# A change to a kernel

A Trainium2 kernel in raw Bass. Each change is traced through the code before it is run; then its result is given, and at the end why.

## The inputs

From the reference program:

~~~python
kernel_name = 'mk_lm_tower_d1_tok_ids2048_r4_e46c6d'
~~~

The reference program's inputs, by name, type and shape:

~~~text
x: int32 [16, 256]
L0_tok_emb_table: float32 [128, 512]
L0_tok_norm_weight: float32 [512]
L0_tok_proj_weight: float32 [512, 512]
L0_attn_Wq: float32 [512, 512]
L0_attn_Wk: float32 [512, 512]
L0_attn_Wv: float32 [512, 512]
L0_attn_Wo: float32 [512, 512]
L0_attn_gamma: float32 [32]
L0_attn_beta: float32 [32]
L0_ffn_SU_ug: float32 [512]
L0_ffn_SU_dp: float32 [2048]
L0_ffn_Wscale_ug: float32 [4096]
L0_ffn_Wscale_dp: float32 [512]
L0_ffn_W_up: float32 [2048, 512]
L0_ffn_W_gate: float32 [2048, 512]
L0_ffn_W_down: float32 [512, 2048]
~~~

## The kernel

This version passes the check below. Parts that the changes do not touch are left out, as marked.

~~~python
from contextlib import ExitStack
import concourse.bass as bass
from concourse import mybir
ALU = mybir.AluOpType
ACT = mybir.ActivationFunctionType
AX = mybir.AxisListType
F32 = mybir.dt.float32
F16 = mybir.dt.float16
I32 = mybir.dt.int32
U32 = mybir.dt.uint32
P = 128
SLOTS = 32
# ... lines 13 to 15 left out
TINY = 1e-30
EXPONENT = 0x7F800000
RING = 3
# ... lines 19 to 22 left out
WO_SQUARES_AT = (4, 5, 6, 7)
# ... lines 24 to 37 stand in the diff
SLOTS0 = 18
def units_before(s):
    return [UNIT_AT.index(s)] if s in UNIT_AT else []
def units_beside(s):
    return [TURNED + 2 * s, TURNED + 2 * s + 1] if s < UNITS_BESIDE else []
def down_squares(s):
    first = sum(DOWN_SQUARES[:s])
# ... lines 45 to 52 stand in the diff
          w_up, w_gate, w_down, c_square, c_half, c_column, out):
    VOCAB, D = emb.shape
    BATCH, SEQ = x.shape
    DH = gamma.shape[0]
    H = D // DH
    INTER = w_up.shape[0]
    DC = D // P
    FT = INTER // P
    T = 512
    NB = BATCH * SEQ // T
    QUADS = H // 4
    GROUPS = 2 * INTER // 512
    UNITS = GROUPS * DC
# ... lines 66 to 68 left out
    x_rows = x.rearrange("(n s) t -> n (s t)", s=2)
    x_cols = x.rearrange("(n s) (c p) -> n p (s c)", s=2, p=P)
    out_rows = out.rearrange("(n s) (c p) d -> n (s c) p d", s=2, p=P)
# ... lines 72 to 76 left out
    with ctx:
        def sb(name, shape, dt=F32):
            return ctx.enter_context(nc.sbuf_tensor(name, shape, dt))
# ... lines 80 to 85 stand in the diff
        val = sb("val", [P, 2, H, DH + 1], F16)
        wo_t = sb("wo_t", [P, 2, DC, D], F16)
        c16 = sb("c16", [P, 640], F16)
        ident16, cum0, cum1 = c16[:, 0:128], c16[:, 128:384], c16[:, 384:512]
        iota_row = c16[:, 512:640]
# ... lines 91 to 93 left out
        eps_col, iota_col = ccol[:, 0:2], ccol[:, 2:3]
        hid = sb("hid", [P, 2, FT, T], F16)
        xT = sb("xT", [P, 2, DC, T], F16)
        h1 = sb("h1", [P, 2, 4, D])
        oT = sb("oT", [P, QUADS, 2, T], F16)
        prod = sb("prod", [P, 2, T])
# ... lines 100 to 109 stand in the diff
        sg = sb("sg", [P, T])
        x16 = sg[:, :].bitcast(F16).rearrange("p (l d) -> p l d", l=2)
        a32 = sb("a32", [P, T])
        h_row = sb("h_row", [P, D])
        o_out = [a32, a32, a32, h_row]
# ... lines 115 to 131 left out
        HID = [words(hid[:, i // 2, 8 * (i % 2):8 * (i % 2) + 8, :].rearrange("p a b -> p (a b)")) for i in range(4)]
        GU = [words(wgu[:, n, :, :, :, :].rearrange("p a b c d -> p (a b c d)")) for n in range(GROUPS)]
        WD = [words(wd[:, i, :, :, :, :].rearrange("p q a b c -> p (q a b c)")) for i in range(DC)]
        OT, XT = [words(t[:, :, :, :].rearrange("p a b c -> p (a b c)")) for t in (oT, xT)]
# ... lines 136 to 141 left out
        qk2, ones = XT[:, 0:1024], late[:, 1664:1792]
# ... lines 143 to 150 left out
        p16_odd = hid[:, 0, 0:8, :].rearrange("p (l j) t -> p l j t", l=2)
        ident, hada = late[:, 1536:1664], late[:, 1664:1792]
        ss, rn, rnp, inv = [late[:, 1792 + 32 * i:1824 + 32 * i] for i in range(4)]
        eb, eb2, ssd, st4, red, ssw = [late[:, 1920 + 16 * i:1936 + 16 * i] for i in range(6)]
        banks = [ctx.enter_context(nc.psum_tensor(f"bank{i}", [P, 512], F32)) for i in range(8)]
        GATE, UP = banks[0:2], banks[2:4]
        Y = banks[0:4]
        PICK = banks[4:6]
# ... lines 159 to 167 stand in the diff
        names = """c_land e_land nw_land p_land w_land0 w_land1 w_land2 w_land3 par_land h_stored
        gu_land0 gu_land1 gu_land2 gu_land3 gu_land4 gu_land5 gu_land6 gu_land7 d_land0 d_land1 d_land2 d_land3
# ... lines 170 to 173 left out
        feat_ready score_ready a_sq a_hi a_lo v_hi v_lo wo_hi wo_lo wo_scale wo_sum
        wv_sq wv_ss wv_diag wo_sq pow_asked pow_given qk_turned qk_copied
# ... lines 176 to 181 stand in the diff
        flip_ready xc_done xhada_ready xThi_done xT_done
        gate_ready up_ready silu_done a_done ah_done al_done y_ready y_done y_last_done""".split()
        S = {n: sem(n) for n in names}
# ... lines 185 to 188 left out
        def unit_raw(x):
            if x < UNITS:
# ... lines 191 to 209 stand in the diff
            if x < TURNED:
                return S["st_lo"], x + 1
            return turning(x), 16 * ((x - TURNED) // RING + 1)
# ... lines 213 to 219 stand in the diff
        block = ctx.enter_context(nc.Block())
        @block.sync
        def _(sp):
# ... lines 223 to 248 left out
            sp.wait_ge(S["qk_ready"], 1)
# ... lines 250 to 259 stand in the diff
                nc.sync.dma_start(ids_c[:, :], x_cols[n, :, :]).then_inc(S["idc_land"], 16)
            def unit_turn(x):
                if x < UNITS:
                    sp.wait_ge(S["st_low"], x - TURNED + 1)
                else:
                    sp.wait_ge(S["st_lo"], x - UNITS + TURNED + 1)
                nc.sync.dma_start_transpose(unit_home(x), stage_of(x).rearrange("p l d -> p (l d)"))\
                    .then_inc(turning(x), 16)
            def o_turn(n, q):
                if q == 0:
                    sp.wait_ge(S["wo_ready"], 4 * n)
                sp.wait_ge(S["ol_done"], QUADS * n + q + 1)
                nc.sync.dma_start_transpose(oT[:, q, :, :].rearrange("p l (m t) -> p (l m) t", t=P),
                                            o16.rearrange("p l d -> p (l d)")).then_inc(S["oT_land"], 16)
            def x_turn(n, m):
                sp.wait_ge(S["xl_done"], 4 * n + m + 1)
# ... lines 276 to 309 stand in the diff
        def _(pool):
# ... lines 311 to 350 left out
            def product(n, h):
                if h < H:
                    pool.wait_ge(S["ph_done"], H * n + h + 1)
                    pair_of_head = p_pair(n, h)
# ... lines 355 to 360 stand in the diff
                    q = sums_at.index(s)
                    pool.wait_ge(S["oh_done"], QUADS * n + q + 1)
# ... lines 363 to 376 left out
            def feed(b, s):
                if s < FT:
                    pool.wait_ge(S["ah_done"], FT * b + s + 1)
                    nc.gpsimd.tensor_tensor(hid[:, 1, s, :], a32[:, :], hid[:, 0, s, :], ALU.subtract)\
                        .then_inc(S["al_done"], 1)
            def row_power(m):
                pool.wait_ge(S["ve_done"], m + 1)
# ... lines 384 to 389 stand in the diff
                if s == 10:
# ... lines 391 to 398 left out
            def pair(b, s):
                if s:
                    product(b + 1, s)
                feed(b, s)
                if s == 0:
# ... lines 404 to 409 stand in the diff
                product(1, s)
                attend(1, s)
                if s == BOUND_BESIDE + 1:
# ... lines 413 to 420 stand in the diff
        @block.vector
        def _(dve):
# ... lines 423 to 449 left out
            def unit_low(x):
# ... lines 451 to 456 left out
                else:
                    nc.vector.scalar_tensor_tensor(stage_of(x)[:, 1, :], unit_raw(x), unit_scale(x), stage_of(x)[:, 0, :],
# ... lines 459 to 466 stand in the diff
                link(nc.vector.tensor_tensor(v[:, :, 1, :], v[:, :, 0, :], v[:, :, 1, :], ALU.subtract))
                nc.vector.scalar_tensor_tensor(v[:, :, 0, :], v[:, :, 0, :], 2.0, v[:, :, 1, :], ALU.mult, ALU.subtract)\
# ... lines 469 to 481 stand in the diff
                e, e2 = eb[:, c], eb2[:, c]
# ... lines 483 to 504 left out
            def fit_scale():
# ... lines 506 to 512 left out
                link(nc.vector.tensor_tensor(gl[:, 12:13], gl[:, 12:13], gl[:, 8:9], ALU.mult))
# ... lines 514 to 530 stand in the diff
            dve.wait_ge(S["hada16_ready"], 1)
            link(nc.vector.memset(ones, 1.0))
# ... lines 533 to 618 left out
# ... lines 619 to 631 stand in the diff
                for k in range(2):
                    z = HEADS[k][:, :, DH:DH + 1].rearrange("p (m h) a -> p m (h a)", m=2)
                    last = nc.vector.tensor_tensor(zr[:, 2 * k:2 * k + 2, :], z,
# ... lines 635 to 651 left out
            def xT_low(n, m):
                dve.wait_ge(S["xThi_done"], 4 * n + m + 1)
                c = slice(m * P, (m + 1) * P)
                nc.vector.tensor_tensor(xT[:, 1, :, c], PICK[1][:, :].rearrange("p (k t) -> p k t", t=P), xT[:, 0, :, c],
                                        ALU.subtract).then_inc(S["xT_done"], 1)
            def row_of(n, m):
                return h1[:, n % 2, m, :] if isinstance(n, int) else h1[:, bass.ds(n % 2, 1), m, :].rearrange("p a d -> p (a d)")
            def row_sum(n, m):
                i = 4 * n + m
# ... lines 661 to 666 stand in the diff
# ... lines 667 to 697 left out
            def tail():
                for m in range(4):
# ... lines 700 to 713 left out
                    if m == 3:
# ... lines 715 to 720 stand in the diff
                if s < FT:
                    i = FT * b + s
                    dve.wait_ge(S["silu_done"], i + 1)
                    dve.wait_ge(S["up_ready"], i + 1)
                    if s:
                        dve.wait_ge(S["al_done"], i)
                    nc.vector.scalar_tensor_tensor(a32[:, :], bank[:, :], kap[:, s:s + 1], sg[:, :],
                                                   ALU.mult, ALU.mult).then_inc(S["a_done"], 1)
            def finish(b, m):
                i = 4 * b + m
                dve.wait_ge(S["y_ready"], i + 1)
                if m:
                    dve.wait_ge(S["stored"], 16 * i)
                nc.vector.scalar_tensor_tensor(o_out[m][:, :], Y[m][:, :], k_d,
                                               h1[:, bass.ds(b % 2, 1), m, :].rearrange("p a d -> p (a d)"),
                                               ALU.mult, ALU.add).then_inc(S["y_done" if m < 3 else "y_last_done"], 1)
            att_low(0)
            att_low(1)
            for s in range(SLOTS0):
# ... lines 740 to 757 left out
                if s == 9:
# ... lines 759 to 782 stand in the diff
                    bound_low(1)
# ... lines 784 to 787 left out
                if s == FIT_BESIDE + 1:
                    bound_low(2)
                if s == FIT_BESIDE + 2:
# ... lines 791 to 797 stand in the diff
# ... lines 798 to 813 left out
        def _(act):
            squares = {}
            def square_sum(dst, src, name, unused=sg[:, :], **kw):
                if squares:
                    act.wait_ge(S[squares["last"]], squares[squares["last"]])
                squares[name] = squares.get(name, 0) + 1
                squares["last"] = name
                out = unused if len(src.shape) == 2 else unused.rearrange("p (k d) -> p k d", d=src.shape[2])
                nc.scalar.activation(out, src, ACT.Square, accum_out=dst, **kw).then_inc(S[name], 1)
            def copy(dst, src, **kw):
                return nc.scalar.activation(dst, src, ACT.Copy, **kw)
            def gu_square(n, i):
# ... lines 826 to 829 left out
                square_sum(ss[:, column(n) + i:column(n) + i + 1], raw[n][:, i, :], "gu_ss",
                           unused=sg[:, :] if n < 4 else HID[1][:, 0:512])
            def down_square(j, i):
# ... lines 833 to 839 stand in the diff
                    act.wait_ge(S["turned"], x + 1)
                    copy(wgu[:, n, i, 0, :, :].rearrange("p k f -> p (k f)"), TURN[x % 3][:, :]).then_inc(S["st_hi"], 1)
# ... lines 842 to 846 left out
                if x < UNITS:
                    act.wait_ge(S["gu_scaled"], x // 8 + 1)
                    copy(unit_raw(x), unit_raw(x), scale=unit_scale(x)).then_inc(S["st_scaled"], 1)
# ... lines 850 to 856 stand in the diff
# ... lines 857 to 910 left out
            def product(n, s):
                if s == 0 and not first(n):
                    act.wait_ge(S["count_ready"], n + 1)
                    act.wait_ge(S["p_done"], H * n)
                    copy(cnt[:, :], COUNT[:, :]).then_inc(S["count_copied"], 1)
# ... lines 916 to 923 stand in the diff
            def head_high(n, q):
                act.wait_ge(S["o_done"], QUADS * n + q + 1)
                if not first(n) and not (isinstance(n, int) and q == 0):
                    act.wait_ge(S["oT_land"], 16 * (QUADS * (n - 1) + q))
# ... lines 928 to 972 left out
            def down_unit(v):
# ... lines 974 to 981 stand in the diff
                    i = FT * b + s
                    act.wait_ge(S["gate_ready"], i + 1)
# ... lines 984 to 989 stand in the diff
# ... lines 990 to 1005 left out
# ... lines 1006 to 1027 stand in the diff
                for s in range(SLOTS):
# ... lines 1029 to 1041 left out
        def _(pe):
# ... lines 1043 to 1050 left out
            def split_mm(dst, w, v, first, final):
                mm(dst, w[0], v[0], start=first, stop=False)
                mm(dst, w[0], v[1], start=False, stop=False)
                return mm(dst, w[1], v[0], start=False, stop=final)
# ... lines 1055 to 1061 left out
            def unit_turn(x):
                n, i = unit_place(x)
                ring_wait(x)
                pe.wait_ge(S["st_diag"], x + 1)
                turn(TURN[x % 3], lambda k: raw[n][:, i, k * P:(k + 1) * P], lambda k: unit_diag[x % 4], S["turned"])
            def wo_turn(k):
                ring_wait(TURNED + k)
# ... lines 1069 to 1082 stand in the diff
            def small_unit(u):
# ... lines 1084 to 1114 left out
            for i in range(2):
                pe.wait_ge(S["t_copied"], 8 + 4 * i)
                for k in range(DC):
                    last = mm(QKV[i][:, :], xTf[:, k * P:(k + 1) * P], small_t[1 + i][:, k, :],
                              start=(k == 0), stop=(k == DC - 1))
                last.then_inc(S["qk_ready"], 1)
# ... lines 1121 to 1128 stand in the diff
            count(0, COUNT0)
# ... lines 1130 to 1149 left out
            def wo_sum():
                pe.wait_ge(S["prm_copied"], 1)
                pe.wait_ge(S["wo_scale"], 1)
                mm(SUMS[:, 0:2], ones, st4[:, 4:6], start=True, stop=True).then_inc(S["wo_sum"], 1)
            def attend(n, s):
                if s == 0 and not first(n):
# ... lines 1156 to 1171 stand in the diff
                if s in heads_at:
                    q = heads_at.index(s)
                    pe.wait_ge(S["pl_done"], H * n + 4 * q + 4)
# ... lines 1175 to 1214 left out
            def x_mix(n, m):
# ... lines 1216 to 1219 left out
# ... lines 1220 to 1225 stand in the diff
                if m == 0 and first(n):
                    pe.wait_ge(S["oT_done"], QUADS)
# ... lines 1228 to 1248 left out
            def feed_half(s, half, bank, done):
                n, i = 2 * (s // 4) + half, s % 4
                for k in range(DC):
# ... lines 1252 to 1257 stand in the diff
                    pe.wait_ge(S["al_done"], FT * b + 4 * part + 4)
                    if part == 0:
                        pe.wait_ge(S["silu_done"], FT * b + FT - 1)
# ... lines 1261 to 1282 stand in the diff
            for s in range(SLOTS0):
# ... lines 1284 to 1290 left out
                if s in WO_UNIT_AT:
# ... lines 1292 to 1334 stand in the diff
        "L0_attn_Wo", "L0_attn_gamma", "L0_attn_beta", "L0_ffn_SU_ug", "L0_ffn_SU_dp", "L0_ffn_Wscale_ug",
# ... lines 1336 to 1345 left out
    half = np.concatenate([ident, causal[:P], causal[P:, P:], np.tile(np.arange(P), (P, 1))], axis=1)
# ... lines 1347 to 1365 left out
~~~

## The check

Each version is built for the chip and then run in the instruction-level simulator with its race detector on. The run must end, and the outputs must be finite and agree with the reference within bounds. A version can fail by a data race, a semaphore race, a deadlock, NaN or inf, wrong values, a read of memory that it has not written, or a refusal by the build. The simulator fills memory that was never written with NaN and refuses most reads of bytes that still belong to an earlier tile. The race detector takes semaphore waits and drains, with what follows from them, as order. Queue order serves between TensorE's matmuls and transposes, except in the row-tile case below; on another engine it does not order a compute instruction's write after an earlier compute instruction's read, whatever the distance. It also counts as data races, when nothing orders them, two engines on one PSUM bank and 32-partition quadrant, reads included; two matmuls from different row tiles of one tiling mode into one bank and quadrant; and two Pool instructions in which different Q7 cores both read or both write the same 16 partitions, the cores being counted from each operand's start partition. A wait on an engine's compute instruction covers its earlier compute instructions. Most reads of SBUF or PSUM bytes last written under another tensor's name are refused, padding included.

## Change 1, to the kernel above

~~~diff
--- before.py
+++ after.py
@@ -24,14 +24,22 @@
 WO_UNIT_AT = (13, 14, 15, 16)
 DOWN_SQUARES = (3, 3, 3, 3, 2, 2)
 BOUND_BESIDE, FIT_BESIDE = 1, 6
-MIX_BESIDE = (2, 2, 3, 3, 4, 4, 5, 5, 6, 6, 7, 7, 8, 8, 9, 9)
-SPLIT_BESIDE = (10, 10, 10, 11, 11, 11, 12, 12, 12, 13, 13, 13, 14, 14, 14, 15)
+MIXED_BEFORE = 4
+MIX_BESIDE = (2, 3, 4, 5, 6, 7, 8, 8, 9, 10, 11, 12)
+SPLIT_BESIDE = (9, 10, 11, 13, 13, 13, 14, 14, 14, 15, 15, 15, 16, 16, 17, 18)
+HADA_BESIDE = (10, 11, 12, 14, 14, 15, 15, 16, 16, 17, 18, 18, 19, 20, 21, 22)
 DOWN_ORDER = (3, 2, 0, 1)
 SUMS_AT = (4, 8, 12, 15)
 ROWS_AT = (17, 19, 21, 23)
 WO_AT = (18, 20, 22, 24)
 X_LOW_AT = (20, 22, 24, 26)
 X_MIX_AT = (23, 25, 27, 29)
+FETCH_AT = {0: ((1, 0), (1, 1)), 1: ((1, 2), (1, 3)), 3: ((2, 0), (2, 1)), 4: ((2, 2), (2, 3)),
+            7: ((3, 0), (3, 1)), 8: ((3, 2), (3, 3))}
+NEXT_AT = (12, 14, 18, 25)
+NEXT_AT0 = (11, 13, 15, 17)
+P_TURN_AT = {0: ((1, 0), (1, 1)), 1: ((1, 2), (1, 3)), 5: ((2, 0), (2, 1), (2, 2), (2, 3)),
+             9: ((3, 0), (3, 1), (3, 2), (3, 3))}
 HEADS_AT0 = (4, 8, 12, 16)
 O_AT0 = (5, 9, 13, 16)
 O_FLIP_AT0 = (6, 10, 14, 17)
@@ -45,8 +53,12 @@
     return range(first, first + DOWN_SQUARES[s]) if s < len(DOWN_SQUARES) else ()
 def down_splits(s):
     return [v for v in range(16) if SPLIT_BESIDE[v] == s]
-def down_third(s, i):
-    return down_splits(s - 1)[i:i + 1]
+def down_hadas(s):
+    return [v for v in range(16) if HADA_BESIDE[v] == s]
+def fetched(n, q, m):
+    if q == 0:
+        return 0, 4 * (n - 1) + m
+    return 1 + m, 3 * (n - 1) + q - 1
 def first(n):
     return isinstance(n, int) and n == 0
 def tower(nc, x, emb, norm_w, proj_w, wq, wk, wv, wo, gamma, beta, su_ug, su_dp, wsc_ug, wsc_dp,
@@ -80,6 +92,7 @@
         def sem(name):
             return ctx.enter_context(nc.semaphore(name))
         h_table = nc.dram_tensor("h_table", [VOCAB, D], F32, kind="Internal").ap()
+        att_tables = [nc.dram_tensor(f"att_table{q}", [VOCAB, 8 * P], F16, kind="Internal").ap() for q in range(QUADS)]
         wgu = sb("wgu", [P, GROUPS, 4, 2, DC, P], F16)
         wd = sb("wd", [P, DC, FT // 4, 2, 4, P], F16)
         att = sb("att", [P, 2, H, P], F16)
@@ -100,10 +113,16 @@
         x_mid = prod[:, 0, :]
         xn16 = prod[:, 1, :].bitcast(F16)
         p16 = sb("p16", [P, 2, 4, T], F16)
-        onehot = p16[:, 1, 3, :].rearrange("p (c v) -> p c v", c=4)
+        onehot0 = p16[:, 1, 3, :].rearrange("p (c v) -> p c v", c=4)
         cnt = sb("cnt", [P, T])
         onehotT = sb("onehotT", [P, T], F16)
+        onehot = onehotT[:, :].rearrange("p (c v) -> p c v", c=4)
+        p_even = att[:, :, :, :].rearrange("p l h v -> p (l h v)").rearrange("p (l j t) -> p l j t", l=2, j=4)
+        PB = [p_even, p16]
         ids_b = sb("ids_b", [P, T], I32)
+        stages = [ids_b[:, :].bitcast(F16)]
+        stages += [hid[:, l, f:f + 2, :].rearrange("p a b -> p (a b)") for f in (FT - 2, FT - 4) for l in range(2)]
+        ids_p = sb("ids_p", [P, 4], I32)
         ids_c = sb("ids_c", [P, 4], I32)
         ids_f = sb("ids_f", [P, 4])
         wide = sb("wide", [P, D])
@@ -159,9 +178,10 @@
         COUNT = banks[7]
         HEADS = [banks[6 + i][:, 0:8 * (DH + 1)].rearrange("p (i d) -> p i d", d=DH + 1) for i in range(2)]
         WOUT = banks[6:8]
-        GATE0, UP0, D_HADA = [banks[0], banks[1]] * 4 + [banks[0]] * 8, banks[2], [banks[3], banks[1]]
+        D_HADA = banks[4:6]
         COUNT0 = banks[2]
         SUMS = banks[3]
+        BOUND = [banks[3], banks[4], banks[4]]
         TURN_SMALL = [banks[4], banks[5], banks[0], banks[1]] * 3 + [banks[0], banks[3]] * 2
         TURN = banks[0:3]
         VT, PROJ, QKV, QK_TURN, SCORE = banks[6], banks[7], [banks[7], banks[6], banks[1]], banks[4:6], banks[4:8]
@@ -176,6 +196,7 @@
         gu_ss gu_rn gu_pow gu_scaled turned st_diag st_scaled st_hi st_lo st_low turn_land0 turn_land1 turn_land2
         d_ss d_mix sc_ready bound_asked bound_sum bound_low bound_pow bound_done
         d_hada d_hi d_lo oT_land xn_land
+        tab_stored idp_land pg_land0 pg_land1 pg_land2 pg_land3 pg_land4 pt_land0 pt_land1 pt_land2 pt_land3 pt_land4 ps_done
         onehotT_ready onehot_ready count_ready count_copied picked p_done ph_done pl_done
         heads_ready den_done rden_done o_done oh_done ol_done o_flipped oT_done
         wo_ready h1_done bn_done mv_done ve_done rstd_done xs_done xa_done xm_done xh_done xl_done
@@ -191,19 +212,19 @@
                 n, i = unit_place(x)
                 return raw[n][:, i, :]
             v = x - UNITS
-            return WD[DOWN_ORDER[v // 4]][:, 512 * (v % 4):512 * (v % 4) + 512]
+            return WD[DOWN_ORDER[v % 4]][:, 512 * (v // 4):512 * (v // 4) + 512]
         def unit_scale(x):
             if x < UNITS:
                 n, i = unit_place(x)
                 return rn[:, column(n) + i:column(n) + i + 1]
-            dt = DOWN_ORDER[(x - UNITS) // 4]
+            dt = DOWN_ORDER[(x - UNITS) % 4]
             return wsd_s[:, dt:dt + 1]
         def unit_home(x):
             if x < UNITS:
                 n, i = unit_place(x)
                 return wgu[:, n, i, :, :, :].rearrange("p l k f -> p (l k) f")
             v = x - UNITS
-            return wd[:, DOWN_ORDER[v // 4], v % 4, :, :, :].rearrange("p l f d -> p (l f) d")
+            return wd[:, DOWN_ORDER[v % 4], v // 4, :, :, :].rearrange("p l f d -> p (l f) d")
         def turning(x):
             return S[f"turn_land{(x - TURNED) % RING}"]
         def landed(x):
@@ -213,7 +234,9 @@
         def stage_of(x):
             return stage[(x - TURNED) % RING]
         def p_pair(n, h):
-            return p16_odd if first(n) and h // 4 % 2 else p16
+            if first(n):
+                return p16_odd if h // 4 % 2 else p16
+            return PB[h // 4 % 2]
         def pair_columns(v, g):
             return v[:, :].rearrange("p (w c) -> p w c", w=2)[:, :, 4 * g:4 * g + 4]
         ctx.enter_context(nc.allow_non_contiguous_dma(reason="short columns"))
@@ -250,10 +273,26 @@
             down_load(0)
             sp.wait_ge(S["qk_ready"], 2)
             down_load(1)
-            def load_ids_rows(n):
+            def store_tables():
+                sp.wait_ge(S["a_lo"], 4)
+                for q in range(QUADS):
+                    nc.sync.dma_start(att_tables[q].rearrange("t (l h v) -> t l h v", l=2, v=P),
+                                      att[:, :, 4 * q:4 * q + 4, :]).then_inc(S["tab_stored"], 16)
+            def load_gather_ids(n):
                 sp.wait_ge(S["c_land"], 16)
-                sp.wait_ge(S["onehotT_ready"], n)
-                nc.sync.dma_start(ids_b[:, :], x_rows[n:n + 1, :].broadcast_to([P, T])).then_inc(S["ids_land"], 16)
+                nc.sync.dma_start(ids_p[:, :], x_cols[n, :, :]).then_inc(S["idp_land"], 16)
+            def p_turn(n, q, m):
+                way, g = fetched(n, q, m)
+                sp.wait_ge(S[f"pg_land{way}"], 16 * g + 16)
+                if n == 1 and q == 0 and m == 0:
+                    sp.wait_ge(S["tab_stored"], 64)
+                    sp.wait_ge(S["picked"], H)
+                if n == 1 and q == 1 and m == 0:
+                    sp.wait_ge(S["heads_ready"], QUADS)
+                elif m == 0 and (n, q) != (1, 0):
+                    sp.wait_ge(S["heads_ready"], QUADS * n + q - 1)
+                nc.sync.dma_start_transpose(PB[q % 2][:, :, :, m * P:(m + 1) * P].rearrange("p l j t -> p (l j) t"),
+                                            stages[way]).then_inc(S[f"pt_land{way}"], 16)
             def load_ids_columns(n):
                 sp.wait_ge(S["c_land"], 16)
                 sp.wait_ge(S["hrow_land"], 64 * n)
@@ -276,34 +315,67 @@
                 sp.wait_ge(S["xhada_ready"], 4 * n + m)
                 nc.sync.dma_start_transpose(xn16.rearrange("p (k t) -> p k t", t=P),
                                             x16.rearrange("p l d -> p (l d)")).then_inc(S["xn_land"], 16)
-            def block_io(b):
-                if b + 1 < NB:
-                    if b:
-                        for q in range(QUADS):
-                            o_turn(b + 1, q)
-                    x_turn(b + 1, 0)
+            def store(b, m):
+                sp.wait_ge(S["c_land"], 16)
+                if m < 3:
+                    sp.wait_ge(S["y_done"], 3 * b + m + 1)
+                else:
+                    sp.wait_ge(S["y_last_done"], b + 1)
+                nc.sync.dma_start(out_rows[b, m, :, :], o_out[m][:, :]).then_inc(S["stored"], 16)
+            def last_unit_turns(s):
+                for v in down_splits(s):
+                    unit_turn(UNITS + v)
+            def first_block():
+                for s in range(SUMS_AT[3] + 1):
+                    for x in units_beside(s) + [UNITS + v for v in down_splits(s)]:
+                        unit_turn(x)
+                    for q, m in P_TURN_AT.get(s, ()):
+                        p_turn(1, q, m)
+                    if s == 10:
+                        load_gather_ids(2)
+                    if s in (13, 15):
+                        p_turn(2, 0, (s - 13) // 2)
+                    if s in SUMS_AT:
+                        o_turn(1, SUMS_AT.index(s))
+                for s in (16, 17, 18):
+                    last_unit_turns(s)
+                p_turn(2, 0, 2)
                 for m in range(4):
-                    if b + 2 < NB and m == 2:
-                        load_ids_rows(b + 2)
-                    if b + 2 < NB and m == 3:
-                        load_ids_columns(b + 2)
-                    sp.wait_ge(S["c_land"], 16)
+                    x_turn(1, m)
+                p_turn(2, 0, 3)
+                load_ids_columns(2)
+                for m in range(4):
+                    store(0, m)
+            def block_io(b, n):
+                for q in range(QUADS):
+                    for m in range(4):
+                        if q < 3:
+                            p_turn(n, q + 1, m)
+                        elif n < NB - 1 and m < 2:
+                            p_turn(n + 1, 0, m)
+                    if q == 2 and n < NB - 1:
+                        load_gather_ids(n + 1)
+                    o_turn(n, q)
+                if n < NB - 1:
+                    p_turn(n + 1, 0, 2)
+                x_turn(n, 0)
+                for m in range(4):
+                    if m == 3 and n < NB - 1:
+                        p_turn(n + 1, 0, 3)
+                        load_ids_columns(n + 1)
+                    store(b, m)
                     if m < 3:
-                        sp.wait_ge(S["y_done"], 3 * b + m + 1)
-                    else:
-                        sp.wait_ge(S["y_last_done"], b + 1)
-                    nc.sync.dma_start(out_rows[b, m, :, :], o_out[m][:, :]).then_inc(S["stored"], 16)
-                    if b + 1 < NB and m < 3:
-                        x_turn(b + 1, m + 1)
-            load_ids_rows(1)
+                        x_turn(n, m + 1)
+            load_gather_ids(1)
+            store_tables()
             load_ids_columns(1)
-            for s in range(SUMS_AT[3] + 1):
-                for x in units_beside(s) + [UNITS + v for v in down_splits(s)]:
-                    unit_turn(x)
-                if s in SUMS_AT:
-                    o_turn(1, SUMS_AT.index(s))
-            for b in range(NB):
-                block_io(b)
+            for m in range(4):
+                p_turn(1, 0, m)
+            first_block()
+            for b in range(1, NB - 1):
+                block_io(b, b + 1)
+            for m in range(4):
+                store(NB - 1, m)
             sp.wait_ge(S["stored"], 16 * 4 * NB)
             sp.wait_ge(S["h_stored"], 16)
         @block.gpsimd
@@ -355,6 +427,29 @@
                     nc.gpsimd.tensor_tensor(pair_of_head[:, 1, h % 4, :], prod[:, h % 2, :], pair_of_head[:, 0, h % 4, :],
                                             ALU.subtract)\
                         .then_inc(S["pl_done"], 1)
+            def gather(n, q, m):
+                way, g = fetched(n, q, m)
+                pool.wait_ge(S["h_stored"], 16)
+                pool.wait_ge(S["idp_land"], 16 * n)
+                if first(n - 1) and q == 0 and m == 0:
+                    pool.wait_ge(S["tab_stored"], 64)
+                    pool.wait_ge(S["onehotT_ready"], 1)
+                if q == 1 and m == 0:
+                    if first(n - 1):
+                        pool.wait_ge(S["t_ready"], 20)
+                        pool.wait_ge(S["feat_ready"], 2)
+                    else:
+                        pool.wait_ge(S["y_ready"], 4 * n - 4)
+                if not (first(n - 1) and (q == 1 or q == 0 and m == 0)):
+                    pool.wait_ge(S[f"pt_land{way}"], 16 * g)
+                nc.gpsimd.indirect_dma_start(stages[way], None, att_tables[q],
+                                             bass.IndirectOffsetOnAxis(ids_p[:, m:m + 1].bitcast(U32), axis=0))\
+                    .then_inc(S[f"pg_land{way}"], 16)
+            def fetch(n, s):
+                for q, m in FETCH_AT.get(s, ()):
+                    gather(n, q, m)
+                if s in NEXT_AT and n < NB - 1:
+                    gather(n + 1, 0, NEXT_AT.index(s))
             def attend(n, s):
                 sums_at, wo_at = (O_AT0, ()) if first(n) else (SUMS_AT, WO_AT)
                 if s in sums_at:
@@ -384,6 +479,8 @@
                 power(rstd[:, m:m + 1], ve[:, m:m + 1]).then_inc(S["rstd_done"], 1)
             for s in range(SLOTS0):
                 product(0, s)
+                if s in NEXT_AT0:
+                    gather(1, 0, NEXT_AT0.index(s))
                 attend(0, s)
                 if s == 6:
                     pair_power(1)
@@ -404,6 +501,7 @@
                     product(b + 1, s)
                 attend(b + 1, s)
             for s in range(SLOTS):
+                fetch(1, s)
                 feed(0, s)
                 for x in units_beside(s):
                     unit_low(x)
@@ -413,8 +511,9 @@
                     bound_power(1)
                 if s == FIT_BESIDE + 1:
                     bound_power(2)
-            with pool.Fori(1, NB - 1) as b:
+            for b in range(1, NB - 1):
                 for s in range(SLOTS):
+                    fetch(b + 1, s)
                     pair(b, s)
             for s in range(SLOTS):
                 feed(NB - 1, s)
@@ -459,8 +558,10 @@
                                                    ALU.mult, ALU.subtract).then_inc(S["st_lo"], 1)
             def down_mix(k):
                 dt = DOWN_ORDER[k // 4]
-                if k % 4 == 0:
-                    dve.wait_ge(S["d_ss"], k + 4)
+                if k == 0:
+                    dve.wait_ge(S["d_land3"], 16)
+                if k % 4 == 0 and k >= MIXED_BEFORE:
+                    dve.wait_ge(S["d_ss"], k)
                 v = halves(WD[dt], P << k % 4)
                 if k % 4:
                     dve.wait_ge(S["d_mix"], k)
@@ -469,13 +570,13 @@
                     .then_inc(S["d_mix"], 1)
             def down_unit(v):
                 dve.wait_ge(S["d_hi"], v + 1)
-                w = wd[:, DOWN_ORDER[v // 4], v % 4, :, :, :].rearrange("p l f d -> p l (f d)")
-                half = v % 4 // 2
+                w = wd[:, DOWN_ORDER[v % 4], v // 4, :, :, :].rearrange("p l f d -> p l (f d)")
+                half = v // 8
                 nc.vector.scalar_tensor_tensor(w[:, 1, :], D_HADA[v % 2][:, :], s_w[:, half:half + 1], w[:, 0, :],
                                                ALU.mult, ALU.subtract).then_inc(S["d_lo"], 1)
             def bound_low(i):
                 dve.wait_ge(S["bound_sum"], i + 1)
-                nc.vector.tensor_scalar(red[:, 4 + i:5 + i], SUMS[:, i:i + 1], TINY, None, ALU.max)\
+                nc.vector.tensor_scalar(red[:, 4 + i:5 + i], BOUND[i][:, i:i + 1], TINY, None, ALU.max)\
                     .then_inc(S["bound_low"], 1)
             def half_terms(i):
                 c, cu = slice(8 * i, 8 * i + 8), slice(FT + 8 * i, FT + 8 * i + 8)
@@ -514,17 +615,19 @@
                 link(nc.vector.reciprocal(gl[:, 15:16], gl[:, 12:13]))
                 nc.vector.tensor_scalar(k_d, gl[:, 15:16], 2.0 ** -24 / INTER ** 0.5, None, ALU.mult).then_inc(S["bound_done"], 1)
             def ids(n):
-                dve.wait_ge(S["ids_land"], 16 * (n + 1))
-                dve.wait_ge(S["picked"], H * n)
-                nc.vector.tensor_scalar(onehotT[:, :], ids_b[:, :], iota_col, None, ALU.is_equal)\
-                    .then_inc(S["onehotT_ready"], 1)
+                if first(n):
+                    dve.wait_ge(S["ids_land"], 16)
+                    nc.vector.tensor_scalar(onehotT[:, :], ids_b[:, :], iota_col, None, ALU.is_equal)\
+                        .then_inc(S["onehotT_ready"], 1)
+                else:
+                    dve.wait_ge(S["picked"], H)
+                    dve.wait_ge(S["count_ready"], n)
                 dve.wait_ge(S["idc_land"], 16 * (n + 1))
                 dve.wait_ge(S["onehot_ready"], 2 * n)
                 nc.vector.tensor_copy(ids_f[:, :], ids_c[:, :]).then_inc(S["onehot_ready"], 1)
                 dve.wait_ge(S["onehot_ready"], 2 * n + 1)
-                dve.wait_ge(S["heads_ready"], QUADS * n)
                 for c in range(4):
-                    last = nc.vector.tensor_scalar(onehot[:, c, :], iota_row, ids_f[:, c:c + 1], None, ALU.is_equal)
+                    last = nc.vector.tensor_scalar((onehot0 if first(n) else onehot)[:, c, :], iota_row, ids_f[:, c:c + 1], None, ALU.is_equal)
                 last.then_inc(S["onehot_ready"], 1)
             dve.wait_ge(S["c_land"], 16)
             nc.vector.tensor_copy(hada16[:, :], hada).then_inc(S["hada16_ready"], 1)
@@ -619,13 +722,30 @@
             def product(n, s):
                 if s < H:
                     i = H * n + s
-                    dve.wait_ge(S["picked"], i + 1)
-                    if s == 0:
-                        dve.wait_ge(S["count_copied"], n + 1)
-                    if not (isinstance(n, int) and i < 2):
+                    if first(n):
+                        dve.wait_ge(S["picked"], i + 1)
+                        if s == 0:
+                            dve.wait_ge(S["count_copied"], 1)
+                        if s >= 2:
+                            dve.wait_ge(S["pl_done"], i - 1)
+                        nc.vector.tensor_tensor(prod[:, s % 2, :], PICK[s % 2][:, :], cnt[:, :], ALU.mult)\
+                            .then_inc(S["p_done"], 1)
+                    else:
+                        halves_of = p_pair(n, s)
+                        if s % 4 == 0:
+                            for m in range(4) if s else (3,):
+                                way, g = fetched(n, s // 4, m)
+                                dve.wait_ge(S[f"pt_land{way}"], 16 * g + 16)
+                        if s == 1:
+                            dve.wait_ge(S["xhada_ready"], 4 * n)
                         dve.wait_ge(S["pl_done"], i - 1)
-                    nc.vector.tensor_tensor(prod[:, s % 2, :], PICK[s % 2][:, :], cnt[:, :], ALU.mult)\
-                        .then_inc(S["p_done"], 1)
+                        nc.vector.tensor_tensor(prod[:, s % 2, :], halves_of[:, 0, s % 4, :], halves_of[:, 1, s % 4, :], ALU.add)\
+                            .then_inc(S["ps_done"], 1)
+                        if s == 0:
+                            dve.wait_ge(S["count_copied"], n + 1)
+                        dve.wait_ge(S["ps_done"], i - H + 1)
+                        nc.vector.tensor_tensor(prod[:, s % 2, :], prod[:, s % 2, :], cnt[:, :], ALU.mult)\
+                            .then_inc(S["p_done"], 1)
             def head_rows(n, q):
                 i = QUADS * n + q
                 dve.wait_ge(S["heads_ready"], i + 1)
@@ -661,6 +781,10 @@
                 dve.wait_ge(S["wo_ready"], i + 1)
                 dve.wait_ge(S["hrow_land"], 64 if first(n) else 16 * (i + 1))
                 row = row_of(n, m)
+                if isinstance(n, int) and n == 1 and m < RING:
+                    dve.wait_ge(*landed(UNITS + 13 + m))
+                if isinstance(n, int) and n == 1 and m == RING:
+                    dve.wait_ge(S["bound_done"], 1)
                 nc.vector.scalar_tensor_tensor(row, WOUT[m % 2][:, :], k_o, row if first(n) else h_row[:, :], ALU.mult, ALU.add)\
                     .then_inc(S["h1_done"], 1)
                 dve.wait_ge(S["par_land"], PARAMS)
@@ -715,6 +839,7 @@
                         pair_norm(3)
                 xT_low(0, 2)
                 x_low(0, 3)
+                down_mix(MIXED_BEFORE - 1)
                 xT_low(0, 3)
                 pair_scale(3)
             def feed(b, s, bank):
@@ -759,24 +884,24 @@
                     wo_total()
                 if s == 11:
                     wo_fit()
+            for k in range(MIXED_BEFORE - 1):
+                down_mix(k)
             tail()
             for s in range(SLOTS):
                 if s == 0:
                     ids(1)
                 else:
                     product(1, s)
-                feed(0, s, UP0)
+                feed(0, s, UP[s % 2])
+                for v in down_hadas(s - 1):
+                    down_unit(v)
                 for v in down_splits(s):
                     unit_low(UNITS + v)
-                for v in down_third(s, 0) + down_third(s, 1):
-                    down_unit(v)
                 if s == 0:
                     product(1, s)
-                if s in (20, 24, 28):
-                    finish(0, (s - 20) // 4)
+                if s > FT + 12:
+                    finish(0, s - FT - 13)
                 attend(1, s)
-                for v in down_third(s, 2):
-                    down_unit(v)
                 if s == BOUND_BESIDE:
                     half_terms(1)
                 if s == BOUND_BESIDE + 1:
@@ -791,7 +916,7 @@
                     fit_scale()
                 for k, at in enumerate(MIX_BESIDE):
                     if at == s:
-                        down_mix(k)
+                        down_mix(MIXED_BEFORE + k)
             finish(0, 3)
             with dve.Fori(1, NB - 1) as b:
                 for s in range(SLOTS):
@@ -833,7 +958,10 @@
                 dt = DOWN_ORDER[j]
                 if i == 0:
                     act.wait_ge(S[f"d_land{dt}"], 16)
-                square_sum(ssd[:, 4 * dt + i:4 * dt + i + 1], WD[dt][:, 512 * i:512 * i + 512], "d_ss", unused=HID[1][:, 0:512])
+                    if j == 0:
+                        act.wait_ge(S["d_mix"], MIXED_BEFORE)
+                square_sum(ssd[:, 4 * dt + i:4 * dt + i + 1], WD[dt][:, 512 * i:512 * i + 512], "d_ss", unused=HID[1][:, 0:512],
+                           **({"scale": 2.0 ** (-0.5 * MIXED_BEFORE)} if j == 0 else {}))
             def unit_high(x):
                 if x < TURNED:
                     n, i = unit_place(x)
@@ -850,7 +978,7 @@
                     act.wait_ge(S["st_scaled"], x - TURNED + 1)
                     copy(stage_of(x)[:, 0, :], unit_raw(x)).then_inc(S["st_hi"], 1)
                 else:
-                    act.wait_ge(S["d_mix"], 4 * ((x - UNITS) // 4) + 4)
+                    act.wait_ge(S["d_mix"], 4 * min(x - UNITS, 3) + 4)
                     act.wait_ge(S["bound_done"], 1)
                     copy(stage_of(x)[:, 0, :], unit_raw(x), scale=unit_scale(x)).then_inc(S["st_hi"], 1)
             for dst, src in ((c16[:, :], c_half), (ccol[:, :], c_column), (gb[:, 0:DH], rows(gamma, DH)),
@@ -916,8 +1044,6 @@
                 if s < H:
                     i = H * n + s
                     act.wait_ge(S["p_done"], i + 1)
-                    if s % 4 == 0 and not first(n):
-                        act.wait_ge(S["heads_ready"], QUADS * n + s // 4)
                     if s % 4 == 0 and s >= 8 and first(n):
                         act.wait_ge(S["heads_ready"], s // 4 - 1)
                     copy(p_pair(n, s)[:, 0, s % 4, :], prod[:, s % 2, :]).then_inc(S["ph_done"], 1)
@@ -974,8 +1100,8 @@
                 act.wait_ge(S["d_hada"], v + 1)
                 if v == 0:
                     act.wait_ge(S["bound_done"], 1)
-                half = v % 4 // 2
-                copy(wd[:, DOWN_ORDER[v // 4], v % 4, 0, :, :].rearrange("p f d -> p (f d)"), D_HADA[v % 2][:, :],
+                half = v // 8
+                copy(wd[:, DOWN_ORDER[v % 4], v // 4, 0, :, :].rearrange("p f d -> p (f d)"), D_HADA[v % 2][:, :],
                      scale=s_w[:, half:half + 1]).then_inc(S["d_hi"], 1)
             def feed(b, s, bank, between=()):
                 if s < FT:
@@ -984,6 +1110,9 @@
                     nc.scalar.activation(sg[:, :], bank[:, :], ACT.Silu, scale=sc[:, s:s + 1]).then_inc(S["silu_done"], 1)
             def feed_high(b, s):
                 if s < FT:
+                    if s == FT - 4 and not (isinstance(b, int) and b == NB - 1):
+                        for way in range(1, 5):
+                            act.wait_ge(S[f"pt_land{way}"], 48 * (b + 1))
                     act.wait_ge(S["a_done"], FT * b + s + 1)
                     copy(hid[:, 0, s, :], a32[:, :]).then_inc(S["ah_done"], 1)
             for s in range(SLOTS0):
@@ -1006,22 +1135,18 @@
             for s in range(SLOTS):
                 if s == 8:
                     act.wait_ge(S["sc_ready"], 2)
-                feed(0, s, GATE0[s] if s < FT else None)
+                feed(0, s, GATE[s % 2])
                 for x in units_beside(s):
                     unit_high(x)
-                for v in down_third(s, 0):
-                    down_unit(v)
-                feed_high(0, s)
-                for v in down_third(s, 1):
+                for v in down_hadas(s - 1):
                     down_unit(v)
                 for v in down_splits(s):
                     unit_high(UNITS + v)
+                feed_high(0, s)
                 product(1, s)
                 attend(1, s)
-                for v in down_third(s, 2):
-                    down_unit(v)
                 for i in down_squares(s):
-                    down_square(i // 4, i % 4)
+                    down_square((i // 4 + 1) % 4, i % 4)
             act.wait_ge(S["y_ready"], 4)
             act.wait_ge(S["stored"], 64)
             with act.Fori(1, NB - 1) as b:
@@ -1069,14 +1194,14 @@
                 turn(TURN[(TURNED + k) % 3], lambda i: small_raw[4][:, i, k * P:(k + 1) * P], None, S["t_ready"])
             def bound_sum(i):
                 pe.wait_ge(S["bound_asked"], i + 1)
-                mm(SUMS[:, i:i + 1], ones, st4[:, 8 + i:9 + i], start=True, stop=True).then_inc(S["bound_sum"], 1)
+                mm(BOUND[i][:, i:i + 1], ones, st4[:, 8 + i:9 + i], start=True, stop=True).then_inc(S["bound_sum"], 1)
             def down_hada(v):
                 if v > 1:
                     pe.wait_ge(S["d_lo"], v - 1)
                 if v == 0:
                     pe.wait_ge(S["bound_low"], 3)
                 pe.wait_ge(*landed(UNITS + v))
-                w = wd[:, DOWN_ORDER[v // 4], v % 4, :, :, :].rearrange("p l f d -> p l (f d)")
+                w = wd[:, DOWN_ORDER[v % 4], v // 4, :, :, :].rearrange("p l f d -> p l (f d)")
                 mm(D_HADA[v % 2][:, :], hada16[:, :], w[:, 0, :], start=True, stop=False)
                 mm(D_HADA[v % 2][:, :], hada16[:, :], w[:, 1, :], start=False, stop=True).then_inc(S["d_hada"], 1)
             pe.wait_ge(S["c_land"], 16)
@@ -1121,8 +1246,9 @@
             def count(n, bank):
                 for i in range(2):
                     c = SEQ * i
-                    mm(bank[:, c:c + SEQ], onehot[:, 2 * i, :], cum0, start=True, stop=False)
-                    last = mm(bank[:, c + P:c + SEQ], onehot[:, 2 * i + 1, :], cum1, start=False, stop=True)
+                    tokens = onehot0 if first(n) else onehot
+                    mm(bank[:, c:c + SEQ], tokens[:, 2 * i, :], cum0, start=True, stop=False)
+                    last = mm(bank[:, c + P:c + SEQ], tokens[:, 2 * i + 1, :], cum1, start=False, stop=True)
                 last.then_inc(S["count_ready"], 1)
             pe.wait_ge(S["par_land"], PARAMS)
             pe.wait_ge(S["onehot_ready"], 2)
@@ -1156,16 +1282,13 @@
                     pe.wait_ge(S["onehot_ready"], 2 * n + 2)
                     pe.wait_ge(S["h1_done"], 4 * n)
                     count(n, COUNT)
-                for h in (0, 1) if s == 0 else (s + 1,) if s + 1 < H else ():
-                    i = H * n + h
+                for h in () if not first(n) else (0, 1) if s == 0 else (s + 1,) if s + 1 < H else ():
                     if h == 0:
-                        pe.wait_ge(S["onehotT_ready"], n + 1)
-                    if first(n) and h < 4:
+                        pe.wait_ge(S["onehotT_ready"], 1)
+                    if h < 4:
                         pe.wait_ge(S["a_lo"], h + 1)
-                    if h < 2 and not first(n):
-                        pe.wait_ge(S["xT_done"], 4 * n)
-                    if not (isinstance(n, int) and i < 2):
-                        pe.wait_ge(S["p_done"], i - 1)
+                    if h >= 2:
+                        pe.wait_ge(S["p_done"], h - 1)
                     mm(PICK[h % 2][:, :], att[:, 0, h, :], onehotT[:, :], start=True, stop=False)
                     mm(PICK[h % 2][:, :], att[:, 1, h, :], onehotT[:, :], start=False, stop=True).then_inc(S["picked"], 1)
                 heads_at, wo_at, mix_at = (HEADS_AT0, (), ()) if first(n) else (SUMS_AT, WO_AT, X_MIX_AT)
@@ -1220,6 +1343,8 @@
                 pe.wait_ge(S["xT_done"], 4 * n + m)
                 if first(n) and m == 0:
                     pe.wait_ge(S["hada16_ready"], 1)
+                if n == 1 and m == 0:
+                    pe.wait_ge(S["d_lo"], 16)
                 mm(PICK[1][:, :], hada16[:, :], xn16[:, 0:512], start=True, stop=False)
                 mm(PICK[1][:, :], hada16[:, :], xn16[:, 512:1024], start=False, stop=True).then_inc(S["xhada_ready"], 1)
             def wo_rows(n, m):
@@ -1252,6 +1377,13 @@
                     last = split_mm(bank[:, :], [wgu[:, n, i, l, k, :] for l in range(2)],
                                     [xT[:, l, k, :] for l in range(2)], k == 0, k == DC - 1)
                 last.then_inc(done, 1)
+            def down_rows(b, m, part):
+                c = slice(m * P, m * P + P)
+                for f in range(4 * part, 4 * part + 4):
+                    last = split_mm(Y[m][:, :].rearrange("p (a d) -> p a d", d=P), [hid[:, l, f, c] for l in range(2)],
+                                    [wd[:, :, f // 4, l, f % 4, :] for l in range(2)], f == 0, f == FT - 1)
+                if part == 3:
+                    last.then_inc(S["y_ready"], 1)
             def feed_down(b, s):
                 m, part = (s - FT) // 4, (s - FT) % 4
                 if m == 0:
@@ -1261,22 +1393,28 @@
                         pe.wait_ge(S["a_done"], FT * b + FT - 1)
                 if m == 1 and part == 0:
                     pe.wait_ge(S["a_done"], FT * b + FT)
-                c = slice(m * P, m * P + P)
-                for f in range(4 * part, 4 * part + 4):
-                    last = split_mm(Y[m][:, :].rearrange("p (a d) -> p a d", d=P), [hid[:, l, f, c] for l in range(2)],
-                                    [wd[:, :, f // 4, l, f % 4, :] for l in range(2)], f == 0, f == FT - 1)
-                if part == 3:
-                    last.then_inc(S["y_ready"], 1)
+                down_rows(b, m, part)
+            def feed_down_by_parts(s):
+                part, m = (s - FT) // 4, (s - FT) % 4
+                if m == 0:
+                    pe.wait_ge(S["al_done"], 4 * part + 4)
+                    pe.wait_ge(S["d_lo"], 4 * part + 4)
+                if part == 0:
+                    pe.wait_ge(*((S["silu_done"], FT - 1 + m) if m < 2 else (S["a_done"], FT - 3 + m)))
+                down_rows(0, m, part)
             def feed(b, s):
                 if s < FT:
                     i = FT * b + s
                     if s == 0:
                         pe.wait_ge(S["xT_done"], 4 * b + 4)
-                    if s == 1 and isinstance(b, int):
-                        pe.wait_ge(S["y_last_done"], b)
+                        pe.wait_ge(S["y_done"], 3 * b - 2)
                     if s >= 2:
                         pe.wait_ge(S["a_done"], i - 1)
                     feed_half(s, 0, GATE[s % 2], S["gate_ready"])
+                    if s == 0:
+                        pe.wait_ge(S["y_done"], 3 * b)
+                    if s == 1:
+                        pe.wait_ge(S["y_last_done"], b)
                     feed_half(s, 1, UP[s % 2], S["up_ready"])
                 else:
                     feed_down(b, s)
@@ -1292,43 +1430,32 @@
                     wo_turn(WO_UNIT_AT.index(s))
             tail()
             for s in range(SLOTS):
+                now = down_hadas(s)
                 if s < FT:
                     if s == 0:
                         pe.wait_ge(S["xT_done"], 4)
                         pe.wait_ge(S["wo_lo"], 4)
+                    if s == 1:
+                        pe.wait_ge(S["bound_low"], 1)
                     if s >= 2:
-                        pe.wait_ge(S["silu_done"], s - 1 if s < 9 else s)
+                        pe.wait_ge(S["a_done"], s - 1)
                     pe.wait_ge(*landed(2 * s))
-                    feed_half(s, 0, GATE0[s], S["gate_ready"])
-                    for v in down_third(s, 0):
-                        down_hada(v)
+                    feed_half(s, 0, GATE[s % 2], S["gate_ready"])
                     if s == BOUND_BESIDE + 1:
                         bound_sum(1)
                     if s == FIT_BESIDE + 1:
                         bound_sum(2)
-                    if s:
-                        pe.wait_ge(S["a_done"], s)
                     pe.wait_ge(*landed(2 * s + 1))
-                    feed_half(s, 1, UP0, S["up_ready"])
-                    for v in down_third(s, 1):
-                        down_hada(v)
+                    feed_half(s, 1, UP[s % 2], S["up_ready"])
                 else:
-                    if s == FT:
-                        pe.wait_ge(S["silu_done"], FT)
-                    for v in down_third(s, 0) + down_third(s, 1):
-                        down_hada(v)
-                    if s < FT + 4:
-                        pe.wait_ge(S["d_lo"], 13 + s - FT)
-                    feed_down(0, s)
+                    feed_down_by_parts(s)
+                for v in now:
+                    down_hada(v)
                 attend(1, s)
-                for v in down_third(s, 2):
-                    down_hada(v)
-            pe.wait_ge(S["y_done"], 3)
-            with pe.Fori(1, NB - 1) as b:
+            for b in range(1, NB - 1):
                 for s in range(SLOTS):
                     feed(b, s)
                     attend(b + 1, s)
-                pe.wait_ge(S["y_done"], 3 * b + 3)
             for s in range(SLOTS):
                 feed(NB - 1, s)
 _INS = ["x", "L0_tok_emb_table", "L0_tok_norm_weight", "L0_tok_proj_weight", "L0_attn_Wq", "L0_attn_Wk", "L0_attn_Wv",
~~~

### Trace

1. The hunks in order.
 - Slot tables: MIX and SPLIT tables change; HADA_BESIDE, MIXED_BEFORE, FETCH_AT, NEXT_AT, NEXT_AT0 and P_TURN_AT are new, with `fetched`.
 - Memory: four DRAM `att_table`s, `ids_p`, `PB = [p_even (att), p16]`, `stages` (ids_b and hid f 12..15), `onehot` in `onehotT`.
 - Banks: D_HADA is banks 4 and 5; BOUND is banks 3, 4, 4; block 0 uses GATE/UP.
 - Down units run dt-fastest (`v % 4`, `v // 4`).
 - Semaphores: tab_stored, idp_land, pg_land*, pt_land*, ps_done.
 - SP: store_tables, p_turn, first_block, a new block_io. Pool: gather/fetch, unrolled loop.
 - DVE: four mixes before the tail, product from PB, new waits in row_sum. ACT: scaled squares, pt_land waits. PE: picks only for block 0, down by parts, unrolled loop.

2. Shapes. att is 2*16*128 = 4096 F16 per partition, and p_even is 2*4*512 = 4096. Each stage is 1024 F16; ids_b is 512 I32, the same bytes. A table row is (l, 4 heads, 128). After transposition partition v, block (l j), column t receives att[token, l, h, v]; its sum over l is exactly what the pick matmuls gave. All views keep their tensor's name. New SBUF is 16 bytes per partition.

3. Are the tables complete before a gather? SP waits `a_lo` 4, stores four DMAs, and pool waits `tab_stored` 64, the full total. PE needs a_lo only up to 4 for all 16 heads, so 4 is the whole of att. Overwriting att needs `tab_stored` 64 and `picked` 16; both stand in p_turn(1,0,0).

4. Stage counts. fetched(1,0,m) is way 0, g=m; fetched(2,0,0) is g=4; fetched(2,3,1) is way 2, g=5. A gather waits pt_land 16g and a turn waits pg_land 16g+16, so at most one DMA per semaphore is pending. The skipped pt wait for (1,1,m) is g=0. The full-increment rule for DMA semaphores in the Trainium skill's DMA page is met.

5. PB reuse. q=1 of n=1 writes p16 after heads_ready 4. (1,2) waits 5, when head group 0 has read PB[0]; (1,3) waits 6; (2,0) waits 7. These match the q-2 reader. ACT's removed heads_ready wait is replaced through turn, pt_land, DVE sum, p_done.

6. DVE product for n=1, s=0: pt_land0 16*3+16 = 64 covers all four turns. The sum waits pl_done 15, so prod[0]'s head 14 is finished. ps_done for i=16 is 1, and for the last head 16. The product follows by that wait, which a same-engine read after write needs. For s=1, xn16 shares prod[1]; xhada_ready 4n closes it. For x_mid in prod[0], feed(0,0) waits up_ready, behind PE's xT_done 4, which follows the block's x chain.

7. hid stages. Block 0's gather(1,1,0) waits t_ready 20 and feat_ready 2; the raw placements are left out. Later ones wait y_ready 4n-4, that is 4 for n=2, all of block 0's down reads. ACT writes f=12 only after pt_land1..4 reach 48(b+1), three turns per way per block. The scratch HID[1][0:512] is f 8 and 9, clear of 12..15.

8. ids_p. load_gather_ids(2) comes at SP s=10, after p_turn(1,3,m) at s=9 has waited for the last n=1 gathers. In block_io it follows p_turn(n,3,m) likewise.

9. Down mixing. k=0..3 run before the tail on d_land3. Then d_ss 4, 8, 12 guard k=4, 8, 12; the square order is (i//4+1)%4 = 1,2,3,0, so each dt is squared before mixing. dt 3 is squared after four sum/difference levels, energy times 16; input scale 2^-2 divides it back. Only the total over four slices is invariant; the code that adds them is left out, but scales are one column per dt.
 Unit waits 4, 8, 12, 16 fall at slots 9, 10, 11, 13; the mixes reach 8 at slot 5, 12 at slot 8, 16 at slot 12.

10. Down turns. Raw and home agree: WD[dt] words 512(v//4) and wd[dt, v//4] are the same 2048 bytes. Half v//8 equals the old (v%4)//2 for the same q. HADA v=3 at slot 14 is split at 13; v=15 at 22 is split at 18. DVE's down_unit follows one slot later, and PE waits d_lo v-1. Slot 15 needs d_lo 5 for v=6: v=4 was made at PE slot 14 and closes in DVE slot 15 after up_ready 16, already issued. No cycle.

11. Banks. Bound 0 in bank 3 is guarded by bound_low 1 before UP[1]. D_HADA waits bound_low 3. x_mix on bank 5 waits d_lo 16, produced at DVE slot 23, whose feed is empty. By parts, banks 0..3 wait silu 15, silu 16, a 15, a 16: the right last readers. The four accumulation groups sit in four banks, so no start clears another. Part p waits al_done and d_lo 4p+4. y_done 3b-2, 3b and y_last_done b release banks 0, 1/2 and 3 in feed.

12. Is there a cycle in block 0 at pool slot 13? gather(1,0,1) waits p_turn(1,0,0), hence picked 16. Pool has passed product(0,13), so p_done is 14, just what pick 15 needs; PE issues it early in attend(0,14). O_FLIP for q=2 follows the picks in that slot. SP's load_ids_columns(1) stands ahead of that turn and needs hrow_land 64; where pool issues those gathers for n=0 is left out.

13. Block 1 fetches. Pool s=7 needs turn (1,2,0), at SP slot 5 after o_turn(1,0), served by pool slot 4. Pool s=14 needs (2,0,0) at SP 13: heads_ready 7 from PE slot 12. Pool s=25 needs (2,0,2), placed before the x_turns. finish(0,1) at DVE slot 30 waits stored 16, behind x_turn(1,3), which needs xl from slot 26 and xhada 7 from PE slot 27. This also proceeds.

14. Steady state. store(b,0) precedes x_turn(n,1); store(b,2) needs finish at slot 28, and x_turn(n,3) then serves x_mix at 29. gather s=25 precedes p_turn(n+1,0,3). Every transpose is issued from SP, so there is one transposing stream.

15. In block 1 row writes into h1[1] wait landed(UNITS+13+m) for m < RING, and `bound_done` 1 for m = RING. The match of stage m to row m depends on TURNED % 3 and the stage definition, both left out. The last transposes are at slots 16..18, rows from about 18.

16. No printed line yields a fault. The riskiest new access is the DMA gather into hid f 12..15, closed by y_ready 4n-4 and ACT's pt_land 48(b+1). The remaining doubt is a cycle in block 0 or a stage overlap hidden in omitted lines. The forecast is a pass.

Verdict before the run: it passes the check (chance of passing: 72 in 100).

### Result

The version passed the check. It also gave the right result on a Trainium2 chip.

## Why change 1 passed

A near version deadlocked:

~~~text
DeadlockException: Deadlock detected!
simulate(): machine quiescent with 20 timeline(s) still parked — deadlock:
  core 0 I-114: parked on SemWait { wait: SyncWait { sync_type: semaphore, id: 170, ant_name: Some("st_low"), wait_mode: sem_ge_imm, wait_value: Some(5), wait_reg: None }, receive_overhead_ns: 0 }
  core 0 I-2727: parked on SemWait { wait: SyncWait { sync_type: semaphore, id: 174, ant_name: Some("d_ss"), wait_mode: sem_ge_imm, wait_value: Some(8), wait_reg: None }, receive_overhead_ns: 7 }
[cut]
~~~

From that version to this one:

~~~diff
--- before.py
+++ after.py
@@ -26,5 +26,5 @@
 BOUND_BESIDE, FIT_BESIDE = 1, 6
 MIXED_BEFORE = 4
-MIX_BESIDE = (1, 2, 3, 4, 5, 6, 7, 8, 9, 10, 11, 12)
+MIX_BESIDE = (2, 3, 4, 5, 6, 7, 8, 8, 9, 10, 11, 12)
 SPLIT_BESIDE = (9, 10, 11, 13, 13, 13, 14, 14, 14, 15, 15, 15, 16, 16, 17, 18)
 HADA_BESIDE = (10, 11, 12, 14, 14, 15, 15, 16, 16, 17, 18, 18, 19, 20, 21, 22)
@@ -562,5 +562,5 @@
                     dve.wait_ge(S["d_land3"], 16)
                 if k % 4 == 0 and k >= MIXED_BEFORE:
-                    dve.wait_ge(S["d_ss"], k + 4)
+                    dve.wait_ge(S["d_ss"], k)
                 v = halves(WD[dt], P << k % 4)
                 if k % 4:
@@ -1147,5 +1147,5 @@
                 attend(1, s)
                 for i in down_squares(s):
-                    down_square(i // 4, i % 4)
+                    down_square((i // 4 + 1) % 4, i % 4)
             act.wait_ge(S["y_ready"], 4)
             act.wait_ge(S["stored"], 64)
~~~

The place most easily broken is the first down mix in the block 0 loop. DVE and ACT pace each other slot by slot: ACT's `feed_high(0, s)` waits `a_done` s+1 before issuing the squares of slot s, and `DOWN_SQUARES` brings `d_ss` to 3, 6 and 9 after slots 0, 1 and 2.

In the near version, k=4 stood at slot 1 with wait k+4 = 8, the value in the parked DVE wait. ACT reaches 8 only in slot 2, behind `a_done` 3, which DVE issues in its own slot 2 after that mix. The cycle closes. The parked `st_low` 5 fits: it is likely SP's slot 2 unit turn, held up because Pool's `feed` in slot 2 waits `ah_done` 3.

Here k=4 stands at slot 2 and waits `d_ss` 4, reached in ACT slot 1. The smaller count is right only because `down_square((i // 4 + 1) % 4, i % 4)` squares dt 2 first. k=8 and k=12 need 8 and 12 at slots 6 and 9, while all 16 squares are issued by ACT slot 5. dt 3 comes last, mixed already: it waits `d_mix` 4 and scales by 2^-2. The rule, a wait whose increment sits behind the waiter, comes from the code and the message.

The trace in hindsight. The forecast was right. Step 9 came nearest: it paired counts 4, 8, 12 with the square order 1, 2, 3, 0. It never compared the slot of each `d_ss` wait with the slot of its squares, which is where the near version deadlocked.

Step 9 is false in "k=0..3 run before the tail": k=0..2 do, and `down_mix(MIXED_BEFORE - 1)`, k=3, stands inside the tail. Step 1's "four mixes before the tail" has the same slip. Step 9's "each dt is squared before mixing" fails for dt 3, as its next sentence says.

Steps 7, 12, 14 and 15 rested partly on left-out lines: the raw placements, the n=0 row gathers, the later `finish` slots, and `TURNED` with the stages. The pass and the chip's right result settle those doubts for this version.

To carry over. When work is moved into a slot loop shared by two engines, compare for each moved wait the slot of the wait with the slot that issues the needed count, including what stands ahead of that increment, and check that the counted items are the ones needed.
